# A change to a kernel

A Trainium2 kernel in Tile. Each change is traced through the code before it is run; then its result is given, and at the end why.

## The inputs

From the reference program:

~~~python
kernel_name = 'mk_metaformer_d2_conv_nhwc384_6d6eed'
~~~

The reference program's inputs, by name, type and shape:

~~~text
x: float32 [4, 32, 32, 384]
L0_conv_qkv_w: float32 [1152, 384]
L0_conv_gp_w: float32 [48, 384]
L0_conv_proj_w: float32 [384, 384]
L0_ffn_gate_w: float32 [384, 4]
L0_ffn_gate_b: float32 [4]
L0_ffn_w1: float32 [4, 384, 1536]
L0_ffn_b1: float32 [4, 1536]
L0_ffn_w2: float32 [4, 1536, 384]
L0_ffn_b2: float32 [4, 384]
L1_conv_Wv: float32 [384, 384]
L1_conv_Wa: float32 [972, 384]
L1_conv_Wo: float32 [384, 384]
L1_ffn_c_fc_1: float32 [1536, 32]
L1_ffn_c_fc_2: float32 [1, 12]
L1_ffn_c_proj_1: float32 [32, 1536]
L1_ffn_c_proj_2: float32 [12, 1]
~~~

## The kernel

This version passes the check below. Parts that the changes do not touch are left out, as marked.

~~~python
from contextlib import ExitStack
import concourse.bass as bass
import concourse.tile as tile
from concourse import mybir
from concourse.masks import make_identity
from concourse._compat import with_exitstack
FP = mybir.dt.float32
AF = mybir.ActivationFunctionType
ALU = mybir.AluOpType
AX = mybir.AxisListType
PSUM = bass.MemoryType.PSUM
P = 128
B, IMG, C = 4, 32, 384
NTOK = IMG * IMG
NB = NTOK // P
NT = B * NB
KC = C // P
NH, HD = 12, 32
NG, TOPK = 48, 96
GW = 4 * NG
NE, HID = 4, 1536
NF = HID // P
TAKEN = -3.0e38
QK_SCALE = HD ** -0.5
class Net:
    def __init__(self, tc, cpool, small):
        self.tc, self.nc, self.cpool, self.small = tc, tc.nc, cpool, small
        nc = self.nc
        self.xs = [cpool.tile([P, NB, C], FP, name=f"x_{b}", tag=f"x_{b}") for b in range(B)]
        self.ident = cpool.tile([P, P], FP, name="ident", tag="ident")
        make_identity(nc, self.ident)
        self.eps = {}
        for key, v in (("c", 1e-6), ("t", 1e-5)):
            e = cpool.tile([P, 1], FP, name=f"eps_{key}", tag=f"eps_{key}")
            nc.gpsimd.memset(e, v)
            self.eps[key] = e
    def x(self, i):
        return self.xs[i // NB][:, i % NB, :]
    def ln_stats(self, tiles, key):
        nc, n = self.nc, len(tiles)
        mv = self.small.tile([P, NT, 2], FP, name="ln_mv", tag="ln_mv")
        rs = self.small.tile([P, NT], FP, name="ln_rs", tag="ln_rs")
        for t, i in enumerate(tiles):
            st = self.small.tile([P, 6], FP, name="ln_st", tag="ln_st", bufs=4)
            nc.vector.bn_stats(st, self.x(i))
            nc.vector.bn_aggr(mv[:, t, :], st)
        nc.scalar.activation(rs[:, :n], mv[:, :n, 1], AF.Sqrt, bias=self.eps[key])
        nc.vector.reciprocal(rs[:, :n], rs[:, :n])
        return mv, rs
    def ln_apply(self, xn, i, t, mv, rs):
        self.nc.vector.tensor_scalar(
            xn, self.x(i), mv[:, t, 0:1], rs[:, t : t + 1], ALU.subtract, ALU.mult
        )
    def transposed(self, pool, tag, xn, out, copy):
        ps = pool.tile([P, 512], FP, name="ps_tr", tag=tag)
        for c in range(KC):
            self.nc.tensor.transpose(ps[:, c * P : (c + 1) * P], xn[:, c * P : (c + 1) * P], self.ident)
        copy(out, ps[:, :C].rearrange("p (c t) -> p c t", c=KC))
def attention(net, qkv_wT, gpT, proj_wT):
    tc, nc = net.tc, net.nc
    AHEAD = 6
    with ExitStack() as ctx:
        const = ctx.enter_context(tc.tile_pool(name="at_const", bufs=1))
        big = ctx.enter_context(tc.tile_pool(name="at_big", bufs=1))
        work = ctx.enter_context(tc.tile_pool(name="at_work", bufs=2))
        ep = ctx.enter_context(tc.tile_pool(name="at_e", bufs=NB + AHEAD))
        pp = ctx.enter_context(tc.tile_pool(name="at_p", bufs=4))
        tiny = ctx.enter_context(tc.tile_pool(name="at_tiny", bufs=6))
        ps_s = ctx.enter_context(tc.tile_pool(name="at_ps_s", bufs=2, space=PSUM))
        ps_t = ctx.enter_context(tc.tile_pool(name="at_ps_t", bufs=3, space=PSUM))
        ps_o = ctx.enter_context(tc.tile_pool(name="at_ps_o", bufs=1, space=PSUM))
        wqkv = const.tile([P, KC, 3 * C], FP, name="wqkv")
        nc.scalar.dma_start(out=wqkv, in_=qkv_wT.rearrange("(k p) o -> p k o", p=P))
        gpbd = const.tile([P, KC, GW], FP, name="gpbd")
        nc.gpsimd.memset(gpbd, 0.0)
        for j in range(4):
            nc.scalar.dma_start(
# ... lines 78 to 80 left out
        wproj = const.tile([P, KC, C], FP, name="wproj")
        nc.scalar.dma_start(out=wproj, in_=proj_wT.rearrange("(k p) o -> p k o", p=P))
        ones = const.tile([P, P], FP, name="ones")
        nc.gpsimd.memset(ones, 1.0)
        first = const.tile([P, NH, NG], FP, name="first")
# ... lines 86 to 89 left out
        hsel = const.tile([2 * NG, 2], FP, name="hsel")
# ... lines 91 to 99 left out
        qmbd = const.tile([P, KC, GW], FP, name="qmbd")
        nc.gpsimd.memset(qmbd, 0.0)
        def linear(ps, lhsT, rhs):
            for k in range(KC):
                nc.tensor.matmul(ps, lhsT=lhsT(k), rhs=rhs(k), start=k == 0, stop=k == KC - 1)
        for b in range(B):
            tiles = list(range(b * NB, (b + 1) * NB))
            mv, rs = net.ln_stats(tiles, "c")
            xnT = big.tile([P, KC, NTOK], FP, name="xnT", tag="xnT")
            for t, i in enumerate(tiles):
                xn = work.tile([P, C], FP, name="xn", tag="xn")
                net.ln_apply(xn, i, t, mv, rs)
                net.transposed(ps_t, "pt", xn, xnT[:, :, t * P : (t + 1) * P], nc.scalar.copy)
            qT = big.tile([P, KC, NTOK], FP, name="qT", tag="qT")
            kT = big.tile([P, KC, NTOK], FP, name="kT", tag="kT")
            v = big.tile([P, NB, C], FP, name="v", tag="v")
            for half in range(2):
                cols = slice(half * 512, half * 512 + 512)
                for c in range(KC):
                    for out, base, copy in ((qT, 0, nc.scalar.copy), (kT, C, nc.vector.tensor_copy)):
                        ps = ps_t.tile([P, 512], FP, name="ps_qk", tag="pt")
# ... lines 121 to 124 left out
            for t in range(NB):
                tok = slice(t * P, (t + 1) * P)
                gw = ep.tile([P, 1024], FP, name="gw", tag="e")
# ... lines 128 to 130 left out
                ):
                    ps = ps_t.tile([P, 512], FP, name="ps_qv", tag="pt")
# ... lines 133 to 135 left out
                gs = ps_s.tile([P, 1024], FP, name="gs", tag="s")
# ... lines 137 to 144 left out
                mx = tiny.tile([P, KC, 4], FP, name="g_max", tag="g_max")
# ... lines 146 to 159 left out
            for c in range(KC):
                cols = slice(c * GW, (c + 1) * GW)
                qs = ps_s.tile([P, 1024], FP, name="qsum", tag="s")
# ... lines 163 to 172 left out
                rc = tiny.tile([P, GW], FP, name="rcount", tag="rcount", bufs=1)
# ... lines 174 to 178 left out
            col = tiny.tile([P, NB, NH], FP, name="col", tag="col", bufs=2)
            def topk(t):
                c, r = t // 2, (t % 2) * 2 * NG
                ps = ps_s.tile([P, 1024], FP, name="ps_qm", tag="s")
# ... lines 183 to 188 left out
                given = work.tile([2 * NG, NTOK], FP, name="tk_given", tag="tk_given", bufs=1)
                left = work.tile([2 * NG, NTOK], FP, name="tk_left", tag="tk_left", bufs=1)
                nc.vector.tensor_scalar(given, ps[: 2 * NG, :], 0.0, None, ALU.add)
                yield
                for n in range(TOPK // 8):
                    src = given if n == 0 else left
                    m8 = tiny.tile([2 * NG, 8], FP, name="tk_max", tag="tk_max")
# ... lines 196 to 199 left out
                cp = ps_t.tile([P, 512], FP, name="ps_col", tag="pt")
# ... lines 201 to 208 left out
            def softmax(h, es):
                c, rows = h // 4, slice(32 * (h % 4), 32 * (h % 4) + 32)
                for n in range(NB):
                    ps = ps_s.tile([P, 1024], FP, name="ps_s", tag="s")
# ... lines 213 to 218 left out
                    nmx = tiny.tile([P, 1], FP, name="nmx", tag="nmx")
                    nc.vector.tensor_reduce(nmx, ps, AX.X, ALU.max, negate=True)
                    bias = tiny.tile([P, 1], FP, name="bias", tag="bias")
                    nc.vector.tensor_scalar(bias, nmx, QK_SCALE, None, ALU.mult)
                    e = ep.tile([P, 1024], FP, name="e", tag="e")
                    z = tiny.tile([P, 1], FP, name="z", tag="z")
                    nc.scalar.activation(e, ps, AF.Exp, bias=bias, scale=QK_SCALE, accum_out=z)
                    rz = tiny.tile([P, 1], FP, name="rz", tag="rz")
# ... lines 227 to 230 left out
            def values(h, es, oT, steps, ahead):
                c, j = h // 4, h % 4
                po = ps_o.tile([P, 512], FP, name="ps_o", tag="o")
                def weigh(m, wv, pts):
                    for half in range(2):
                        nc.tensor.matmul(
                            po[32 * half : 32 * half + 32, :], lhsT=wv, rhs=pts[half],
                            start=m == 0, stop=m == NB - 1,
                        )
                held = None
                for m in range(NB):
                    pts = []
                    s2 = tiny.tile([P, 2], FP, name="s2", tag="s2")
                    for half in range(2):
                        ps = ps_t.tile([P, 512], FP, name="ps_p", tag="pt")
# ... lines 246 to 250 left out
                        pT = pp.tile([P, 512], FP, name="pT", tag="pT")
# ... lines 252 to 254 left out
                    d = tiny.tile([P, 1], FP, name="d", tag="d")
# ... lines 256 to 258 left out
                    wv = tiny.tile([P, HD], FP, name="wv", tag="wv")
                    nc.gpsimd.tensor_scalar(
                        wv, v[:, m, h * HD : (h + 1) * HD], d, cm, ALU.mult, ALU.mult
                    )
                    if m >= NB - AHEAD:
                        next(ahead, None)
                    if held:
                        weigh(*held)
                    held = m, wv, pts
                    next(steps, None)
                weigh(*held)
                for half, copy in enumerate((nc.scalar.copy, nc.vector.tensor_copy)):
                    copy(
                        oT[32 * j : 32 * j + 32, c, half * 512 : half * 512 + 512],
                        po[32 * half : 32 * half + 32, :],
                    )
            oT = big.tile([P, KC, NTOK], FP, name="oT", tag="xnT")
            steps = topk(0)
            es = []
            for _ in softmax(0, es):
                next(steps, None)
            for h in range(NH):
                if h % 2 == 0:
                    for _ in steps:
                        pass
                    steps = topk(h // 2 + 1) if h + 2 < NH else iter(())
                nxt = []
                ahead = softmax(h + 1, nxt) if h + 1 < NH else iter(())
                values(h, es, oT, steps, ahead)
                for _ in ahead:
                    pass
                es = nxt
            for t, i in enumerate(tiles):
                ps = ps_t.tile([P, 512], FP, name="ps_proj", tag="pt")
                linear(
                    ps[:, :C], lambda k: oT[:, k, t * P : (t + 1) * P], lambda k: wproj[:, k, :]
                )
                nc.vector.tensor_tensor(net.x(i), net.x(i), ps[:, :C], ALU.add)
def experts(net, gate_w, gate_b, w1, b1, w2, b2):
    tc, nc = net.tc, net.nc
    TB = 512
    with ExitStack() as ctx:
        const = ctx.enter_context(tc.tile_pool(name="ex_const", bufs=1))
        wp1 = ctx.enter_context(tc.tile_pool(name="ex_w1", bufs=2))
        wp2 = ctx.enter_context(tc.tile_pool(name="ex_w2", bufs=5))
        work = ctx.enter_context(tc.tile_pool(name="ex_work", bufs=2))
        hp = ctx.enter_context(tc.tile_pool(name="ex_h", bufs=14))
        ps_h = ctx.enter_context(tc.tile_pool(name="ex_ps_h", bufs=3, space=PSUM))
        ps_y = ctx.enter_context(tc.tile_pool(name="ex_ps_y", bufs=3, space=PSUM))
        ps_g = ctx.enter_context(tc.tile_pool(name="ex_ps_g", bufs=1, space=PSUM))
        def weights(e):
            a = wp1.tile([P, KC, HID], FP, name="w1", tag="w1")
            nc.sync.dma_start(out=a, in_=w1[e].rearrange("(k p) f -> p k f", p=P))
            c = []
            for n in range(3):
                t = wp2.tile([P, 4, C], FP, name="w2", tag="w2")
                nc.sync.dma_start(
                    out=t, in_=w2[e, n * 512 : (n + 1) * 512].rearrange("(k p) o -> p k o", p=P)
                )
                c.append(t)
            return a, c
        wgate = const.tile([P, KC, NE], FP, name="wgate")
        nc.scalar.dma_start(out=wgate, in_=gate_w.rearrange("(k p) e -> p k e", p=P))
        bgate = const.tile([P, NE], FP, name="bgate")
        nc.scalar.dma_start(out=bgate, in_=gate_b.partition_broadcast(P))
        b1r = const.tile([NE * NF, P], FP, name="b1r")
        nc.scalar.dma_start(out=b1r, in_=b1.rearrange("e (f p) -> (e f) p", p=P))
        bias2 = const.tile([P, NE, C], FP, name="bias2")
        nc.scalar.dma_start(out=bias2, in_=b2.partition_broadcast(P))
        ready = weights(0)
        bias1 = const.tile([P, NE * NF], FP, name="bias1")
        ps = ps_h.tile([P, 512], FP, name="ps_b1", tag="h")
        nc.tensor.transpose(ps[:, : NE * NF], b1r, net.ident[: NE * NF, : NE * NF])
        nc.vector.tensor_copy(bias1, ps[:, : NE * NF])
        mv, rs = net.ln_stats(range(NT), "t")
        xnT = const.tile([P, KC, NT * P], FP, name="xnT")
        pg = ps_g.tile([P, NT, NE], FP, name="ps_g")
        for i in range(NT):
            xn = work.tile([P, C], FP, name="xn", tag="xn")
            net.ln_apply(xn, i, i, mv, rs)
            net.transposed(
                ps_h, "h", xn, xnT[:, :, i * P : (i + 1) * P],
                nc.scalar.copy if i % 2 else nc.vector.tensor_copy,
            )
            for k in range(KC):
                nc.tensor.matmul(
                    pg[:, i, :], lhsT=xnT[:, k, i * P : (i + 1) * P], rhs=wgate[:, k, :],
                    start=k == 0, stop=k == KC - 1,
                )
        prob = const.tile([P, NT, NE], FP, name="prob")
        one = const.tile([P, NT], FP, name="one")
        wide = [P, NT, NE]
        nc.vector.tensor_tensor(prob, pg, bgate.unsqueeze(1).to_broadcast(wide), ALU.add)
        nc.vector.tensor_reduce(one, prob, AX.X, ALU.max)
        nc.vector.tensor_tensor(prob, prob, one.unsqueeze(2).to_broadcast(wide), ALU.subtract)
        nc.scalar.activation(prob, prob, AF.Exp)
        nc.vector.tensor_reduce(one, prob, AX.X, ALU.add)
        nc.vector.reciprocal(one, one)
        nc.vector.tensor_tensor(prob, prob, one.unsqueeze(2).to_broadcast(wide), ALU.mult)
        share = const.tile([P, NT, NE], FP, name="share")
        beats = const.tile([P, NT], FP, name="beats")
        better = const.tile([P, NT], FP, name="better")
        for e in range(NE):
            others = [f for f in range(NE) if f != e]
            for n, f in enumerate(others):
                nc.vector.tensor_tensor(
                    better if n == 0 else beats, prob[:, :, f], prob[:, :, e],
                    ALU.is_ge if f < e else ALU.is_gt,
                )
                if n:
                    nc.vector.tensor_tensor(better, better, beats, ALU.add)
            nc.vector.tensor_scalar(better, better, 1.5, None, ALU.is_lt)
            nc.vector.tensor_tensor(share[:, :, e], prob[:, :, e], better, ALU.mult)
        nc.vector.tensor_reduce(one, share, AX.X, ALU.add)
        nc.vector.tensor_scalar(one, one, 1e-9, None, ALU.add)
        nc.vector.reciprocal(one, one)
        nc.vector.tensor_tensor(share, share, one.unsqueeze(2).to_broadcast(wide), ALU.mult)
        for e in range(NE):
            wa, wb = ready
            for n in range(NT * P // TB):
                hs = []
                for f in range(NF):
                    ps = ps_h.tile([P, TB], FP, name="ps_h", tag="h")
                    for k in range(KC):
                        nc.tensor.matmul(
                            ps, lhsT=wa[:, k, f * P : (f + 1) * P], rhs=xnT[:, k, n * TB : (n + 1) * TB],
                            start=k == 0, stop=k == KC - 1,
                        )
                    h = hp.tile([P, TB], FP, name="h", tag="h")
                    nc.scalar.activation(h, ps, AF.Gelu, bias=bias1[:, e * NF + f : e * NF + f + 1])
                    hs.append(h)
                for t in range(TB // P):
                    i = n * (TB // P) + t
                    ps = ps_y.tile([P, C], FP, name="ps_y", tag="y")
                    for f in range(NF):
                        nc.tensor.matmul(
                            ps, lhsT=hs[f][:, t * P : (t + 1) * P], rhs=wb[f // 4][:, f % 4, :],
                            start=f == 0, stop=f == NF - 1,
                        )
                    m = share[:, i, e : e + 1]
                    nc.vector.scalar_tensor_tensor(net.x(i), bias2[:, e, :], m, net.x(i), ALU.mult, ALU.add)
                    nc.vector.scalar_tensor_tensor(net.x(i), ps, m, net.x(i), ALU.mult, ALU.add)
                if n == 0 and e + 1 < NE:
                    ready = weights(e + 1)
def outlook(net, WvT, WaT, WoT):
    tc, nc = net.tc, net.nc
    K2 = 9
    AW = K2 * K2 * NH
    HW_ = AW // 2
    ND = 25
    PAD = IMG + 4
    DCH = 10
    with ExitStack() as ctx:
        const = ctx.enter_context(tc.tile_pool(name="ol_const", bufs=1))
        big = ctx.enter_context(tc.tile_pool(name="ol_big", bufs=1))
        ap_ = ctx.enter_context(tc.tile_pool(name="ol_attn", bufs=9))
        work = ctx.enter_context(tc.tile_pool(name="ol_work", bufs=2))
        prods = ctx.enter_context(tc.tile_pool(name="ol_prod", bufs=4))
        ps_m = ctx.enter_context(tc.tile_pool(name="ol_ps_m", bufs=2, space=PSUM))
        ps_a = ctx.enter_context(tc.tile_pool(name="ol_ps_a", bufs=1, space=PSUM))
        ps_c = ctx.enter_context(tc.tile_pool(name="ol_ps_c", bufs=1, space=PSUM))
        ps_b = ctx.enter_context(tc.tile_pool(name="ol_ps_b", bufs=3, space=PSUM))
        wv = const.tile([P, KC, C], FP, name="wv")
        nc.sync.dma_start(out=wv, in_=WvT.rearrange("(k p) o -> p k o", p=P))
        wa = const.tile([P, KC, AW], FP, name="wa")
        nc.sync.dma_start(out=wa, in_=WaT.rearrange("(k p) o -> p k o", p=P))
        wo = const.tile([P, KC, C], FP, name="wo")
        nc.sync.dma_start(out=wo, in_=WoT.rearrange("(k p) o -> p k o", p=P))
        zeros = const.tile([P, ND * NH], FP, name="zeros")
        nc.gpsimd.memset(zeros, 0.0)
        shift = {}
        for dy in (-1, 0, 1):
            for dx in (-1, 0, 1):
                for s in (0,) if dy == 0 else (0, -dy):
                    m = const.tile([P, P], FP, name=f"shift_{dy}_{dx}_{s}", tag=f"shift_{dy}_{dx}_{s}")
                    nc.gpsimd.memset(m, 0.0)
                    nc.gpsimd.affine_select(
                        out=m, in_=m, compare_op=ALU.not_equal, fill=1.0,
                        base=IMG * dy + dx + P * s, pattern=[[-1, P]], channel_multiplier=1,
                    )
                    if dx:
                        edge = 0 if dx == 1 else IMG - 1
                        nc.gpsimd.memset(m.rearrange("p (r x) -> p r x", x=IMG)[:, :, edge : edge + 1], 0.0)
                    shift[dy, dx, s] = m
        spread = const.tile([DCH * NH, DCH * NH, HD], FP, name="spread")
        nc.vector.tensor_copy(
            spread,
            net.ident[: DCH * NH, : DCH * NH].unsqueeze(2).to_broadcast([DCH * NH, DCH * NH, HD]),
        )
        vpad = const.tile([P, KC, PAD, PAD], FP, name="vpad")
        nc.vector.memset(vpad, 0.0)
        mv, rs = net.ln_stats(range(NT), "c")
        for b in range(B):
            xnT = big.tile([P, KC, NTOK], FP, name="xnT", tag="xnT")
            for t in range(NB):
                i = b * NB + t
                xn = work.tile([P, C], FP, name="xn", tag="xn")
                net.ln_apply(xn, i, i, mv, rs)
                net.transposed(ps_m, "m", xn, xnT[:, :, t * P : (t + 1) * P], nc.scalar.copy)
            attn = []
            for t in range(NB):
                pa = ps_a.tile([P, 2, 512], FP, name="ps_a", tag="a")
                for hh in range(2):
                    for k in range(KC):
                        nc.tensor.matmul(
                            pa[:, hh, :HW_], lhsT=xnT[:, k, t * P : (t + 1) * P],
                            rhs=wa[:, k, hh * HW_ : (hh + 1) * HW_], start=k == 0, stop=k == KC - 1,
                        )
                a = ap_.tile([P, K2, K2, NH], FP, name="attn", tag="attn")
                for hh in range(2):
                    heads = slice(6 * hh, 6 * hh + 6)
                    mx = work.tile([P, K2, 6], FP, name="a_max", tag="a_max")
                    given = pa[:, hh, :HW_].rearrange("p (a q h) -> p a q h", a=K2, q=K2)
                    nc.vector.tensor_reduce(mx, given.rearrange("p a q h -> p a h q"), AX.X, ALU.max)
                    nc.vector.tensor_tensor(
                        a[:, :, :, heads], given,
                        mx.unsqueeze(2).to_broadcast([P, K2, K2, 6]), ALU.subtract,
                    )
                flat = a.rearrange("p a q h -> p (a q h)")
                nc.scalar.activation(flat, flat, AF.Exp, scale=QK_SCALE)
                sm = work.tile([P, K2, NH], FP, name="a_sum", tag="a_sum")
                nc.vector.tensor_reduce(sm, a.rearrange("p a q h -> p a h q"), AX.X, ALU.add)
                nc.vector.reciprocal(sm, sm)
                nc.gpsimd.tensor_tensor(a, a, sm.unsqueeze(2).to_broadcast([P, K2, K2, NH]), ALU.mult)
                attn.append(a)
            for c in range(KC):
                for half in range(2):
                    ps = ps_m.tile([P, 512], FP, name="ps_v", tag="m")
                    for k in range(KC):
                        nc.tensor.matmul(
                            ps, lhsT=wv[:, k, c * P : (c + 1) * P],
                            rhs=xnT[:, k, half * 512 : half * 512 + 512], start=k == 0, stop=k == KC - 1,
                        )
                    nc.scalar.copy(
                        vpad[:, c, 2 + 16 * half : 18 + 16 * half, 2 : 2 + IMG],
                        ps.rearrange("p (y x) -> p y x", x=IMG),
                    )
            for half in range(2):
                cos = []
                for t in range(4 * half, 4 * half + 4):
                    pc = ps_c.tile([P, 512], FP, name="ps_c", tag="c")
# ... lines 500 to 515 left out
                    co = work.tile([P, ND * NH], FP, name="co", tag="co", bufs=5)
                    nc.scalar.copy(co, pc[:, : ND * NH])
                    cos.append(co)
                coT = work.tile([DCH * NH, 3, 512], FP, name="coT", tag="coT")
                for ch in range(3):
                    n = min(DCH, ND - DCH * ch) * NH
                    ps = ps_m.tile([P, 512], FP, name="ps_ct", tag="m")
# ... lines 523 to 528 left out
                y = work.tile([P, KC, 512], FP, name="y", tag="y")
                for c in range(KC):
                    acc = y[:, c, :].rearrange("p (y x) -> p y x", x=IMG)
                    for d in range(ND):
                        ch, l = d // DCH, d % DCH
                        n = min(DCH, ND - DCH * ch) * NH
                        ps = ps_b.tile([P, 512], FP, name="ps_b", tag="b")
# ... lines 536 to 545 left out
                        pr = prods.tile([P, 512], FP, name="prod", tag="prod")
                        nc.vector.tensor_tensor(pr.rearrange("p (y x) -> p y x", x=IMG), ps3, src, ALU.mult)
                        nc.gpsimd.tensor_tensor(y[:, c, :], y[:, c, :], pr, ALU.add)
                for t in range(4):
                    i = b * NB + 4 * half + t
                    ps = ps_m.tile([P, 512], FP, name="ps_wo", tag="m")
# ... lines 552 to 557 left out
def kron_ffn(net, fc1T, fc2, proj1T, proj2, out):
    tc, nc = net.tc, net.nc
    A, K = 32, 12
    TB = 512
    with ExitStack() as ctx:
        const = ctx.enter_context(tc.tile_pool(name="kf_const", bufs=1))
        work = ctx.enter_context(tc.tile_pool(name="kf_work", bufs=3))
        hp = ctx.enter_context(tc.tile_pool(name="kf_h", bufs=4))
        ps_h = ctx.enter_context(tc.tile_pool(name="kf_ps_h", bufs=3, space=PSUM))
        ps_y = ctx.enter_context(tc.tile_pool(name="kf_ps_y", bufs=2, space=PSUM))
        ps_m = ctx.enter_context(tc.tile_pool(name="kf_ps_m", bufs=3, space=PSUM))
        wf = const.tile([A, HID], FP, name="wf")
        nc.sync.dma_start(out=wf, in_=fc1T)
        wp = const.tile([P, NF, A], FP, name="wp")
        nc.sync.dma_start(out=wp, in_=proj1T.rearrange("(f p) a -> p f a", p=P))
        f2 = const.tile([P, K], FP, name="f2")
        nc.sync.dma_start(out=f2, in_=fc2.rearrange("a b -> (a b)").partition_broadcast(P))
        p2 = const.tile([P, K], FP, name="p2")
        nc.sync.dma_start(out=p2, in_=proj2.rearrange("a b -> (a b)").partition_broadcast(P))
        wide = [P, A, K]
        mv, rs = net.ln_stats(range(NT), "t")
        for n in range(NT * P // TB):
            pt = ps_m.tile([P, 512], FP, name="ps_x", tag="m")
            for t in range(TB // P):
                i = n * (TB // P) + t
                xn = work.tile([P, C], FP, name="xn", tag="xn")
                net.ln_apply(xn, i, i, mv, rs)
                xn3 = xn.rearrange("p (a k) -> p a k", k=K)
                nc.gpsimd.tensor_tensor(xn3, xn3, f2.unsqueeze(1).to_broadcast(wide), ALU.mult)
                xr = work.tile([P, A], FP, name="xr", tag="xr")
                nc.vector.tensor_reduce(xr, xn3, AX.X, ALU.add)
                nc.tensor.transpose(pt[:A, t * P : (t + 1) * P], xr, net.ident)
            xrT = work.tile([A, TB], FP, name="xrT", tag="xrT")
            nc.vector.tensor_copy(xrT, pt[:A, :])
            py = ps_y.tile([P, TB], FP, name="ps_y", tag="y")
            for f in range(NF):
                ps = ps_h.tile([P, TB], FP, name="ps_h", tag="h")
                nc.tensor.matmul(ps, lhsT=wf[:, f * P : (f + 1) * P], rhs=xrT, start=True, stop=True)
                h = hp.tile([P, TB], FP, name="h", tag="h")
                nc.scalar.activation(h, ps, AF.Gelu)
                nc.tensor.matmul(py[:A, :], lhsT=wp[:, f, :], rhs=h, start=f == 0, stop=f == NF - 1)
            yT = work.tile([A, TB], FP, name="yT", tag="yT")
            nc.vector.tensor_copy(yT, py[:A, :])
            po = ps_m.tile([P, 512], FP, name="ps_yt", tag="m")
            for t in range(TB // P):
                i = n * (TB // P) + t
                nc.tensor.transpose(po[:, t * A : (t + 1) * A], yT[:, t * P : (t + 1) * P], net.ident[:A, :A])
                o = work.tile([P, C], FP, name="o", tag="o")
                nc.vector.tensor_tensor(
                    o.rearrange("p (a k) -> p a k", k=K),
                    po[:, t * A : (t + 1) * A].unsqueeze(2).to_broadcast(wide),
                    p2.unsqueeze(1).to_broadcast(wide), ALU.mult,
                )
                nc.gpsimd.tensor_tensor(o, o, net.x(i), ALU.add)
                nc.sync.dma_start(out=out[i * P : (i + 1) * P, :], in_=o)
@with_exitstack
def metaformer_kernel(
    ctx: ExitStack,
    tc: tile.TileContext,
    x, qkv_wT, gpT, proj_wT, gate_w, gate_b, w1, b1, w2, b2,
    WvT, WaT, WoT, fc1T, fc2, proj1T, proj2, out,
):
    cpool = ctx.enter_context(tc.tile_pool(name="cpool", bufs=1))
    small = ctx.enter_context(tc.tile_pool(name="small", bufs=2))
    net = Net(tc, cpool, small)
    for b in range(B):
        for half in range(2):
            tiles = slice(4 * half, 4 * half + 4)
            r = b * NTOK + half * 512
            tc.nc.sync.dma_start(
                out=net.xs[b][:, tiles, :], in_=x[r : r + 512, :].rearrange("(t p) c -> p t c", p=P)
            )
    attention(net, qkv_wT, gpT, proj_wT)
    experts(net, gate_w, gate_b, w1, b1, w2, b2)
    outlook(net, WvT, WaT, WoT)
    kron_ffn(net, fc1T, fc2, proj1T, proj2, out)
def laid_out(i):
    import numpy as np
    a = {k: np.asarray(v) for k, v in i.items()}
    wa = a["L1_conv_Wa"].reshape(2, 6, 9, 9, C)
    return {
        "x": a["x"].reshape(-1, C),
        "qkv_wT": a["L0_conv_qkv_w"].T,
        "gpT": a["L0_conv_gp_w"].reshape(NH, NG, HD).transpose(0, 2, 1).reshape(NH * HD, NG),
        "proj_wT": a["L0_conv_proj_w"].T,
        "gate_w": a["L0_ffn_gate_w"],
        "gate_b": a["L0_ffn_gate_b"],
        "w1": a["L0_ffn_w1"],
        "b1": a["L0_ffn_b1"],
        "w2": a["L0_ffn_w2"],
        "b2": a["L0_ffn_b2"],
        "WvT": a["L1_conv_Wv"].T,
        "WaT": wa.transpose(0, 2, 3, 1, 4).reshape(-1, C).T,
        "WoT": a["L1_conv_Wo"].T,
        "fc1T": a["L1_ffn_c_fc_1"].T,
        "fc2": a["L1_ffn_c_fc_2"],
        "proj1T": a["L1_ffn_c_proj_1"].T,
        "proj2": a["L1_ffn_c_proj_2"],
    }
def kernel(**inputs):
    import numpy as np
    import concourse.bacc as bacc
    from concourse.bass_utils import run_bass_kernel_spmd
    nc = bacc.Bacc("TRN2", target_bir_lowering=False, num_devices=1)
    arrays, args = {}, []
    for name, a in laid_out(inputs).items():
        a = np.ascontiguousarray(a)
        arrays[f"in_{name}_dram"] = a
        args.append(
            nc.dram_tensor(f"in_{name}_dram", a.shape, mybir.dt.from_np(a.dtype), kind="ExternalInput").ap()
        )
    args.append(nc.dram_tensor("out_dram", (NT * P, C), FP, kind="ExternalOutput").ap())
    with tile.TileContext(nc) as tc:
        metaformer_kernel(tc, *args)
    r = run_bass_kernel_spmd(nc, [arrays], core_ids=[0])
    return r.results[0]["out_dram"].reshape(B, IMG, IMG, C)
~~~

## The check

Each version is built for the chip and then run in the instruction-level simulator with its race detector on. The run must end, and the outputs must be finite and agree with the reference within bounds. A version can fail by a data race, a semaphore race, a deadlock, NaN or inf, wrong values, a read of memory that it has not written, or a refusal by the build. The simulator fills memory that was never written with NaN and refuses most reads of bytes that still belong to an earlier tile. Tile gives a tile its slot at its first write; tiles of one tag take their slots in the order in which the code first writes them, while other ready work may be reordered; a deadlock over slots is found when the kernel is built.

## Change 1, to the kernel above

~~~diff
--- before.py
+++ after.py
@@ -22,6 +22,8 @@
 NF = HID // P
 TAKEN = -3.0e38
 QK_SCALE = HD ** -0.5
+XB = 512
+NXB = (2 * NT * P + NE * (XB - 1)) // XB
 class Net:
     def __init__(self, tc, cpool, small):
         self.tc, self.nc, self.cpool, self.small = tc, tc.nc, cpool, small
@@ -34,6 +36,16 @@
             e = cpool.tile([P, 1], FP, name=f"eps_{key}", tag=f"eps_{key}")
             nc.gpsimd.memset(e, v)
             self.eps[key] = e
+    def slots(self, dram):
+        self.xg = dram.tile([NXB * XB, C], FP, name="xg")
+        self.yg = dram.tile([NXB * XB, C], FP, name="yg")
+        none = self.cpool.tile([P, C], FP, name="none", tag="none")
+        self.nc.gpsimd.memset(none, 0.0)
+        n = NXB * XB // P
+        self.nc.sync.dma_start(
+            out=self.xg.rearrange("(t p) c -> p t c", p=P),
+            in_=none.unsqueeze(1).to_broadcast([P, n, C]),
+        )
     def x(self, i):
         return self.xs[i // NB][:, i % NB, :]
     def ln_stats(self, tiles, key):
@@ -294,55 +306,59 @@
                     ps[:, :C], lambda k: oT[:, k, t * P : (t + 1) * P], lambda k: wproj[:, k, :]
                 )
                 nc.vector.tensor_tensor(net.x(i), net.x(i), ps[:, :C], ALU.add)
-def experts(net, gate_w, gate_b, w1, b1, w2, b2):
+def experts(net, gate_w, gate_b, wup, wdown):
     tc, nc = net.tc, net.nc
-    TB = 512
+    TB, NBLK, NSLOT = XB, NXB, NXB * XB
+    TT = TB // P
+    BIG = float(4 * NSLOT)
+    I32 = mybir.dt.int32
     with ExitStack() as ctx:
         const = ctx.enter_context(tc.tile_pool(name="ex_const", bufs=1))
         wp1 = ctx.enter_context(tc.tile_pool(name="ex_w1", bufs=2))
-        wp2 = ctx.enter_context(tc.tile_pool(name="ex_w2", bufs=5))
-        work = ctx.enter_context(tc.tile_pool(name="ex_work", bufs=2))
+        wp2 = ctx.enter_context(tc.tile_pool(name="ex_w2", bufs=2))
+        work = ctx.enter_context(tc.tile_pool(name="ex_work", bufs=4))
+        blk = ctx.enter_context(tc.tile_pool(name="ex_blk", bufs=2))
         hp = ctx.enter_context(tc.tile_pool(name="ex_h", bufs=14))
         ps_h = ctx.enter_context(tc.tile_pool(name="ex_ps_h", bufs=3, space=PSUM))
         ps_y = ctx.enter_context(tc.tile_pool(name="ex_ps_y", bufs=3, space=PSUM))
         ps_g = ctx.enter_context(tc.tile_pool(name="ex_ps_g", bufs=1, space=PSUM))
-        def weights(e):
-            a = wp1.tile([P, KC, HID], FP, name="w1", tag="w1")
-            nc.sync.dma_start(out=a, in_=w1[e].rearrange("(k p) f -> p k f", p=P))
-            c = []
-            for n in range(3):
-                t = wp2.tile([P, 4, C], FP, name="w2", tag="w2")
-                nc.sync.dma_start(
-                    out=t, in_=w2[e, n * 512 : (n + 1) * 512].rearrange("(k p) o -> p k o", p=P)
-                )
-                c.append(t)
-            return a, c
+        xg, yg = net.xg, net.yg
         wgate = const.tile([P, KC, NE], FP, name="wgate")
         nc.scalar.dma_start(out=wgate, in_=gate_w.rearrange("(k p) e -> p k e", p=P))
         bgate = const.tile([P, NE], FP, name="bgate")
         nc.scalar.dma_start(out=bgate, in_=gate_b.partition_broadcast(P))
-        b1r = const.tile([NE * NF, P], FP, name="b1r")
-        nc.scalar.dma_start(out=b1r, in_=b1.rearrange("e (f p) -> (e f) p", p=P))
-        bias2 = const.tile([P, NE, C], FP, name="bias2")
-        nc.scalar.dma_start(out=bias2, in_=b2.partition_broadcast(P))
-        ready = weights(0)
-        bias1 = const.tile([P, NE * NF], FP, name="bias1")
-        ps = ps_h.tile([P, 512], FP, name="ps_b1", tag="h")
-        nc.tensor.transpose(ps[:, : NE * NF], b1r, net.ident[: NE * NF, : NE * NF])
-        nc.vector.tensor_copy(bias1, ps[:, : NE * NF])
+        ones = const.tile([P, P], FP, name="ones")
+        nc.gpsimd.memset(ones, 1.0)
+        before = const.tile([P, P], FP, name="before")
+        nc.gpsimd.affine_select(
+            out=before, in_=ones, compare_op=ALU.is_ge, fill=0.0,
+            base=-1, pattern=[[1, P]], channel_multiplier=-1,
+        )
+        NSTEP = NT * P // TB
+        steps = const.tile([P, NE, NSTEP], FP, name="steps")
+        nc.gpsimd.iota(
+            steps, pattern=[[0, NE], [TB, NSTEP]], base=0, channel_multiplier=0,
+            allow_small_or_imprecise_dtypes=True,
+        )
+        number = const.tile([P, NBLK], FP, name="number")
+        nc.gpsimd.iota(
+            number, pattern=[[1, NBLK]], base=0, channel_multiplier=0,
+            allow_small_or_imprecise_dtypes=True,
+        )
+        lane = const.tile([P, 1], FP, name="lane")
+        nc.gpsimd.iota(
+            lane, pattern=[[0, 1]], base=0, channel_multiplier=1, allow_small_or_imprecise_dtypes=True,
+        )
         mv, rs = net.ln_stats(range(NT), "t")
-        xnT = const.tile([P, KC, NT * P], FP, name="xnT")
         pg = ps_g.tile([P, NT, NE], FP, name="ps_g")
         for i in range(NT):
             xn = work.tile([P, C], FP, name="xn", tag="xn")
             net.ln_apply(xn, i, i, mv, rs)
-            net.transposed(
-                ps_h, "h", xn, xnT[:, :, i * P : (i + 1) * P],
-                nc.scalar.copy if i % 2 else nc.vector.tensor_copy,
-            )
+            xnT = work.tile([P, KC, P], FP, name="xnT", tag="xnT")
+            net.transposed(ps_h, "h", xn, xnT, nc.scalar.copy if i % 2 else nc.vector.tensor_copy)
             for k in range(KC):
                 nc.tensor.matmul(
-                    pg[:, i, :], lhsT=xnT[:, k, i * P : (i + 1) * P], rhs=wgate[:, k, :],
+                    pg[:, i, :], lhsT=xnT[:, k, :], rhs=wgate[:, k, :],
                     start=k == 0, stop=k == KC - 1,
                 )
         prob = const.tile([P, NT, NE], FP, name="prob")
@@ -356,6 +372,7 @@
         nc.vector.reciprocal(one, one)
         nc.vector.tensor_tensor(prob, prob, one.unsqueeze(2).to_broadcast(wide), ALU.mult)
         share = const.tile([P, NT, NE], FP, name="share")
+        sel = const.tile([P, NT, NE], FP, name="sel")
         beats = const.tile([P, NT], FP, name="beats")
         better = const.tile([P, NT], FP, name="better")
         for e in range(NE):
@@ -367,39 +384,131 @@
                 )
                 if n:
                     nc.vector.tensor_tensor(better, better, beats, ALU.add)
-            nc.vector.tensor_scalar(better, better, 1.5, None, ALU.is_lt)
-            nc.vector.tensor_tensor(share[:, :, e], prob[:, :, e], better, ALU.mult)
+            nc.vector.tensor_scalar(sel[:, :, e], better, 1.5, None, ALU.is_lt)
+        nc.vector.tensor_tensor(share, prob, sel, ALU.mult)
         nc.vector.tensor_reduce(one, share, AX.X, ALU.add)
         nc.vector.tensor_scalar(one, one, 1e-9, None, ALU.add)
         nc.vector.reciprocal(one, one)
         nc.vector.tensor_tensor(share, share, one.unsqueeze(2).to_broadcast(wide), ALU.mult)
-        for e in range(NE):
-            wa, wb = ready
-            for n in range(NT * P // TB):
-                hs = []
+        run = [const.tile([P, NT, NE], FP, name=f"run_{n}", tag=f"run_{n}") for n in range(2)]
+        src, d = sel, 1
+        while d < NT:
+            dst = run[0] if src is not run[0] else run[1]
+            nc.vector.tensor_copy(dst[:, :d, :], src[:, :d, :])
+            nc.vector.tensor_tensor(dst[:, d:, :], src[:, d:, :], src[:, : NT - d, :], ALU.add)
+            src, d = dst, 2 * d
+        pos = src
+        count = pos[:, NT - 1, :]
+        pc = ps_h.tile([P, 512], FP, name="ps_count", tag="h")
+        nc.tensor.matmul(pc[:, :NE], lhsT=before, rhs=count, start=True, stop=True)
+        nc.tensor.matmul(pc[:, NE : 2 * NE], lhsT=ones, rhs=count, start=True, stop=True)
+        counts = const.tile([P, 2 * NE], FP, name="counts")
+        nc.vector.tensor_copy(counts, pc[:, : 2 * NE])
+        fills = const.tile([P, NE, NSTEP], FP, name="fills")
+        nc.vector.tensor_tensor(
+            fills, counts[:, NE:].unsqueeze(2).to_broadcast([P, NE, NSTEP]), steps, ALU.is_gt
+        )
+        blocks = const.tile([P, NE], FP, name="blocks")
+        nc.vector.tensor_reduce(blocks, fills, AX.X, ALU.add)
+        ends = const.tile([P, NE], FP, name="ends")
+        nc.vector.tensor_copy(ends[:, 0:1], blocks[:, 0:1])
+        for e in range(1, NE):
+            nc.vector.tensor_tensor(ends[:, e : e + 1], ends[:, e - 1 : e], blocks[:, e : e + 1], ALU.add)
+        base = const.tile([P, NE], FP, name="base")
+        nc.vector.tensor_tensor(base, ends, blocks, ALU.subtract)
+        nc.vector.tensor_scalar(base, base, float(TB), -1.0, ALU.mult, ALU.add)
+        nc.vector.tensor_tensor(base, base, counts[:, :NE], ALU.add)
+        nc.vector.tensor_tensor(pos, pos, base.unsqueeze(1).to_broadcast(wide), ALU.add)
+        past = const.tile([P, NBLK, NE - 1], FP, name="past")
+        nc.vector.tensor_tensor(
+            past, number.unsqueeze(2).to_broadcast([P, NBLK, NE - 1]),
+            ends[:, : NE - 1].unsqueeze(1).to_broadcast([P, NBLK, NE - 1]), ALU.is_ge,
+        )
+        owner = const.tile([P, NBLK], FP, name="owner")
+        nc.vector.tensor_reduce(owner, past, AX.X, ALU.add)
+        nc.vector.tensor_scalar(owner, owner, float(P), lane, ALU.mult, ALU.add)
+        rows = const.tile([P, NBLK], I32, name="rows")
+        nc.vector.tensor_copy(rows, owner)
+        part = const.tile([P, NT, NE], FP, name="part")
+        slot = [const.tile([P, NT], FP, name=f"slot_{n}", tag=f"slot_{n}") for n in range(2)]
+        weight = [const.tile([P, NT], FP, name=f"weight_{n}", tag=f"weight_{n}") for n in range(2)]
+        index = [const.tile([P, NT], I32, name=f"index_{n}", tag=f"index_{n}") for n in range(2)]
+        nc.vector.tensor_scalar(part, pos, -1.0, BIG, ALU.mult, ALU.add)
+        nc.vector.tensor_tensor(part, part, sel, ALU.mult)
+        nc.vector.tensor_reduce(slot[0], part, AX.X, ALU.max)
+        nc.vector.tensor_scalar(slot[0], slot[0], -1.0, BIG, ALU.mult, ALU.add)
+        nc.vector.tensor_tensor(part, pos, sel, ALU.mult)
+        nc.vector.tensor_reduce(slot[1], part, AX.X, ALU.max)
+        for n in range(2):
+            nc.vector.tensor_copy(index[n], slot[n])
+            nc.vector.tensor_tensor(part, pos, slot[n].unsqueeze(2).to_broadcast(wide), ALU.is_equal)
+            nc.vector.tensor_tensor(part, part, share, ALU.mult)
+            nc.vector.tensor_reduce(weight[n], part, AX.X, ALU.add)
+        sent = []
+        for i in range(NT):
+            xn = work.tile([P, C], FP, name="xs", tag="xn")
+            net.ln_apply(xn, i, i, mv, rs)
+            for n in range(2):
+                s = nc.gpsimd.indirect_dma_start(
+                    out=xg[:, :], out_offset=bass.IndirectOffsetOnAxis(ap=index[n][:, i : i + 1], axis=0),
+                    in_=xn, in_offset=None,
+                )
+                for o in sent:
+                    tc.declare_no_dep(s.ins, o, reason="slots of tokens are distinct")
+                sent.append(s.ins)
+        def weights(n):
+            up = wp1.tile([P, KC * HID + NF], FP, name="up", tag="up")
+            down = wp2.tile([P, NF * C + C], FP, name="down", tag="down")
+            for t, w in ((up, wup), (down, wdown)):
+                nc.gpsimd.indirect_dma_start(
+                    out=t, out_offset=None, in_=w,
+                    in_offset=bass.IndirectOffsetOnAxis(ap=rows[:, n : n + 1], axis=0),
+                )
+            return up, down
+        for n in range(NBLK):
+            up, down = weights(n)
+            xb = blk.tile([P, TT, C], FP, name="xb", tag="xb")
+            nc.sync.dma_start(
+                out=xb, in_=xg[n * TB : (n + 1) * TB, :].rearrange("(t p) c -> p t c", p=P)
+            )
+            xbT = blk.tile([P, KC, TB], FP, name="xbT", tag="xbT")
+            for t in range(TT):
+                net.transposed(
+                    ps_h, "h", xb[:, t, :], xbT[:, :, t * P : (t + 1) * P],
+                    nc.scalar.copy if t % 2 else nc.vector.tensor_copy,
+                )
+            hs = []
+            for f in range(NF):
+                ps = ps_h.tile([P, TB], FP, name="ps_h", tag="h")
+                for k in range(KC):
+                    o = k * HID + f * P
+                    nc.tensor.matmul(
+                        ps, lhsT=up[:, o : o + P], rhs=xbT[:, k, :], start=k == 0, stop=k == KC - 1,
+                    )
+                h = hp.tile([P, TB], FP, name="h", tag="h")
+                nc.scalar.activation(h, ps, AF.Gelu, bias=up[:, KC * HID + f : KC * HID + f + 1])
+                hs.append(h)
+            for t in range(TT):
+                ps = ps_y.tile([P, C], FP, name="ps_y", tag="y")
                 for f in range(NF):
-                    ps = ps_h.tile([P, TB], FP, name="ps_h", tag="h")
-                    for k in range(KC):
-                        nc.tensor.matmul(
-                            ps, lhsT=wa[:, k, f * P : (f + 1) * P], rhs=xnT[:, k, n * TB : (n + 1) * TB],
-                            start=k == 0, stop=k == KC - 1,
-                        )
-                    h = hp.tile([P, TB], FP, name="h", tag="h")
-                    nc.scalar.activation(h, ps, AF.Gelu, bias=bias1[:, e * NF + f : e * NF + f + 1])
-                    hs.append(h)
-                for t in range(TB // P):
-                    i = n * (TB // P) + t
-                    ps = ps_y.tile([P, C], FP, name="ps_y", tag="y")
-                    for f in range(NF):
-                        nc.tensor.matmul(
-                            ps, lhsT=hs[f][:, t * P : (t + 1) * P], rhs=wb[f // 4][:, f % 4, :],
-                            start=f == 0, stop=f == NF - 1,
-                        )
-                    m = share[:, i, e : e + 1]
-                    nc.vector.scalar_tensor_tensor(net.x(i), bias2[:, e, :], m, net.x(i), ALU.mult, ALU.add)
-                    nc.vector.scalar_tensor_tensor(net.x(i), ps, m, net.x(i), ALU.mult, ALU.add)
-                if n == 0 and e + 1 < NE:
-                    ready = weights(e + 1)
+                    nc.tensor.matmul(
+                        ps, lhsT=hs[f][:, t * P : (t + 1) * P], rhs=down[:, f * C : (f + 1) * C],
+                        start=f == 0, stop=f == NF - 1,
+                    )
+                y = work.tile([P, C], FP, name="y", tag="y")
+                nc.vector.tensor_tensor(y, ps, down[:, NF * C :], ALU.add)
+                r = n * TB + t * P
+                nc.sync.dma_start(out=yg[r : r + P, :], in_=y)
+        for i in range(NT):
+            for n in range(2):
+                y = work.tile([P, C], FP, name="yt", tag="y")
+                nc.gpsimd.indirect_dma_start(
+                    out=y, out_offset=None, in_=yg[:, :],
+                    in_offset=bass.IndirectOffsetOnAxis(ap=index[n][:, i : i + 1], axis=0),
+                )
+                nc.vector.scalar_tensor_tensor(
+                    net.x(i), y, weight[n][:, i : i + 1], net.x(i), ALU.mult, ALU.add
+                )
 def outlook(net, WvT, WaT, WoT):
     tc, nc = net.tc, net.nc
     K2 = 9
@@ -447,13 +556,13 @@
         )
         vpad = const.tile([P, KC, PAD, PAD], FP, name="vpad")
         nc.vector.memset(vpad, 0.0)
-        mv, rs = net.ln_stats(range(NT), "c")
         for b in range(B):
+            mv, rs = net.ln_stats(range(b * NB, (b + 1) * NB), "c")
             xnT = big.tile([P, KC, NTOK], FP, name="xnT", tag="xnT")
             for t in range(NB):
                 i = b * NB + t
                 xn = work.tile([P, C], FP, name="xn", tag="xn")
-                net.ln_apply(xn, i, i, mv, rs)
+                net.ln_apply(xn, i, t, mv, rs)
                 net.transposed(ps_m, "m", xn, xnT[:, :, t * P : (t + 1) * P], nc.scalar.copy)
             attn = []
             for t in range(NB):
@@ -614,11 +723,12 @@
 def metaformer_kernel(
     ctx: ExitStack,
     tc: tile.TileContext,
-    x, qkv_wT, gpT, proj_wT, gate_w, gate_b, w1, b1, w2, b2,
+    x, qkv_wT, gpT, proj_wT, gate_w, gate_b, wup, wdown,
     WvT, WaT, WoT, fc1T, fc2, proj1T, proj2, out,
 ):
     cpool = ctx.enter_context(tc.tile_pool(name="cpool", bufs=1))
     small = ctx.enter_context(tc.tile_pool(name="small", bufs=2))
+    dram = ctx.enter_context(tc.tile_pool(name="dram", bufs=1, space=bass.MemoryType.DRAM))
     net = Net(tc, cpool, small)
     for b in range(B):
         for half in range(2):
@@ -627,14 +737,27 @@
             tc.nc.sync.dma_start(
                 out=net.xs[b][:, tiles, :], in_=x[r : r + 512, :].rearrange("(t p) c -> p t c", p=P)
             )
+    net.slots(dram)
     attention(net, qkv_wT, gpT, proj_wT)
-    experts(net, gate_w, gate_b, w1, b1, w2, b2)
+    experts(net, gate_w, gate_b, wup, wdown)
     outlook(net, WvT, WaT, WoT)
     kron_ffn(net, fc1T, fc2, proj1T, proj2, out)
 def laid_out(i):
     import numpy as np
     a = {k: np.asarray(v) for k, v in i.items()}
     wa = a["L1_conv_Wa"].reshape(2, 6, 9, 9, C)
+    up = np.concatenate(
+        [
+            a["L0_ffn_w1"].reshape(NE, KC, P, HID).transpose(0, 2, 1, 3).reshape(NE, P, -1),
+            a["L0_ffn_b1"].reshape(NE, NF, P).transpose(0, 2, 1),
+        ], axis=2,
+    )
+    down = np.concatenate(
+        [
+            a["L0_ffn_w2"].reshape(NE, NF, P, C).transpose(0, 2, 1, 3).reshape(NE, P, -1),
+            np.broadcast_to(a["L0_ffn_b2"][:, None, :], (NE, P, C)),
+        ], axis=2,
+    )
     return {
         "x": a["x"].reshape(-1, C),
         "qkv_wT": a["L0_conv_qkv_w"].T,
@@ -642,10 +765,8 @@
         "proj_wT": a["L0_conv_proj_w"].T,
         "gate_w": a["L0_ffn_gate_w"],
         "gate_b": a["L0_ffn_gate_b"],
-        "w1": a["L0_ffn_w1"],
-        "b1": a["L0_ffn_b1"],
-        "w2": a["L0_ffn_w2"],
-        "b2": a["L0_ffn_b2"],
+        "wup": up.reshape(NE * P, -1),
+        "wdown": down.reshape(NE * P, -1),
         "WvT": a["L1_conv_Wv"].T,
         "WaT": wa.transpose(0, 2, 3, 1, 4).reshape(-1, C).T,
         "WoT": a["L1_conv_Wo"].T,
~~~

### Trace

1. Hunks in order.
   - Constants `XB`, `NXB`.
   - `Net.slots`: DRAM tiles `xg`, `yg`, SBUF tile `none`, one zero-fill DMA.
   - `experts` head: pools `ex_w2` 2, `ex_work` 4, new `ex_blk`; constants `ones`, `before`, `steps`, `number`, `lane`.
   - Gate loop: `xnT` becomes a rotating work tile.
   - Routing: `sel`, prefix sums `run`, `counts`, `blocks`, `ends`, `base`, `pos`, `owner`, `rows`, `slot`, `index`, `weight`.
   - Scatter into `xg` with `declare_no_dep`; weight gathers; 19 block trips; `yg` stores; gathers back into `net.x(i)`.
   - `outlook`: statistics per batch.
   - Entry and `laid_out`: DRAM pool, `wup`, `wdown`.

2. Block count. `NXB` = (2·4096 + 4·511)//512 = 10236//512 = 19, so `NSLOT` = 9728. The counts of the four experts sum to 8192, and each ceil adds at most 511 rows, so at most floor(10236/512) = 19 blocks are needed. No slot exceeds 9727.

3. SBUF in `experts`, bytes per partition.
   - `up` is (3·1536+12)·4 = 18480, padded to 18496, twice: 36992. `down` is 4992·4 = 19968, twice: 39936.
   - Work has three tags (`xn`, `xnT`, `y`) of 1536, four each: 18432. `blk` is 2·(6144+6144) = 24576. `h` is 14·2048 = 28672. These sum to 148608.
   - Constants come to about 6304. `cpool` is 49152+512+64+1536 = 51264, `small` 896.
   - The total is 207072, against about 208 KiB. It fits.

4. Does `none` (1536 bytes more) break the other layers?
   - `attention`, visible tiles: const 25888, big 49152, work 11264, `e` 57344, `pT` 8192, tiny about 4032, together 155872. With 52160 outside that is 208032, leaving about 4,800. Some lines there are left out, so this sum covers printed tiles only.
   - `outlook`: const 60688, big 12288, attn 9·3904 = 35136, work 35072, prods 8192, together 151376; with 52160 it is 203536. It fits.
   - PSUM in `experts` is 3+3+1 = 7 banks.

5. Who writes `xg` before `xb` reads it? `out=self.xg.rearrange("(t p) c -> p t c", p=P)` writes 128·76 = 9728 rows, all of it, from `none`, zeroed by `memset(none, 0.0)`. The source repeats with step 0, which the Trainium skill allows for a source. Unfilled padding slots therefore hold zeros, and Gelu of the bias stays finite.

6. Prefix sums by hand. d=1: `src` is `sel`, `dst` is `run[0]`; d=2 goes to `run[1]`; d=4 `run[0]`; d=8 `run[1]`; d=16 `run[0]`; d=32 stops. Each trip writes `[:d]` and `[d:]`, covering all 32 tiles, and never writes its own source. `count` at tile 31 is each lane's total.

7. `before`: the condition is -1 - k + m >= 0, so 1 where m > k. With lhsT this gives, for lane m, the sum over lanes below m. `ones` gives totals on all lanes. Both groups use one bank: does the second `start=True` spoil the first? The Trainium skill's PSUM page says it clears bits over the bank, not data, and the first group is a single finished matmul. Both results survive.

8. `fills` compares count with 0, 512, ..., 3584. Count 513 gives 2 and count 4096 gives 8, which is the ceil. `base` = (ends - blocks)·512 - 1 + earlier lanes. Adding the inclusive count makes the first token of an expert land on its block start. The in-place write of `pos` follows the matmul read of `count`; Tile tracks that overlap.

9. Slots. Rank under 1.5, with `is_ge` for f < e and `is_gt` otherwise, marks exactly two experts even on ties. `slot[0]` = BIG - max((BIG - pos)·sel) = the smaller position, with BIG = 38912, exact in fp32. `slot[1]` is the larger. Could an unselected expert have an equal `pos`, for example start-1 against a full predecessor? Yes, but `part*share` multiplies by zero there. Weights are right. Each expert has its own range and each token its own rank, so slots are distinct.

10. `owner`: block number >= ends[0..2] is counted, giving 0..3; surplus blocks get 3, a valid expert. `owner*128 + lane` is at most 511, inside `wup` and `wdown`. The int32 copy holds integers. The iota values are integers at most 3584.

11. Weight layout. `up` row e·128+p holds k·1536+f, then 12 biases. The matmul uses `o = k * HID + f * P`, and the bias column is `KC * HID + f`. `down` uses f·384 and the tail `NF * C`, of length 384. All match `laid_out`, and the argument order matches the dictionary order.

12. Scatters. 64 indirect DMAs write `xg` with dependencies between them waived. The DMA page of the Trainium skill says that nothing orders DMAs across the 16 engines but a wait on the completion semaphore, so with those waits waived here disjointness must carry it; step 9 gives it, within one DMA and between DMAs. Does each still follow the zero fill? Only members of `sent` are waived, so the fill dependency remains. The `xb` read is also not waived against any scatter. The actual rows do not overlap.

13. Slots and order in the block loop. `up`/`down` for n=2 wait for block 0's readers; at n=18 they wait for block 16. Gathers depend on `rows`, not on later work, so no cycle. `hs` holds 12 of 14 slots. `ps_h` rotates 3 and each tile is copied out before it returns. A `y` slot returns after its store to `yg`.

14. Return. Stores cover r = 0 .. 18·512+384 in 128-row steps: all 9728 rows of `yg`. Gathers read `yg[:, :]`, so they follow the stores by Tile's tracking. Then `x += y*weight` for n=0 and 1, with y including b2: the same formula as before, with different summation order.

15. `outlook`: per-batch `ln_stats` fills indices 0..7, and `ln_apply` now uses `t`. Batch b's rows are changed only in trip b, after its statistics are read. `small` has 2 slots. This closes.

16. Operand rules: GpSimd touches SBUF and DRAM only, and in the changed code DVE inputs all start at partition 0. `tensor_scalar` mixes an immediate with the [P,1] `lane`. No PSUM input appears twice in one instruction.

17. Forecast: no fault followed from the printed lines. The riskiest new access is the set of unordered scatters into `xg`, closed by the distinct slots from `nc.vector.tensor_tensor(pos, pos, base.unsqueeze(1).to_broadcast(wide), ALU.add)`. What remains is the builder's handling of the waiver and the narrow space in `attention`. A pass is expected.

Verdict before the run: it passes the check (chance of passing: 75 in 100).

### Result

The version passed the check. It also gave the right result on a Trainium2 chip.

## Why change 1 passed

A near version produced NaN or inf:

~~~text
NonfiniteError: xg_17127 has 174336 nan elements, 88.671875%
~~~

From that version to this one:

~~~diff
--- before.py
+++ after.py
@@ -23,4 +23,6 @@
 TAKEN = -3.0e38
 QK_SCALE = HD ** -0.5
+XB = 512
+NXB = (2 * NT * P + NE * (XB - 1)) // XB
 class Net:
     def __init__(self, tc, cpool, small):
@@ -35,4 +37,14 @@
             nc.gpsimd.memset(e, v)
             self.eps[key] = e
+    def slots(self, dram):
+        self.xg = dram.tile([NXB * XB, C], FP, name="xg")
+        self.yg = dram.tile([NXB * XB, C], FP, name="yg")
+        none = self.cpool.tile([P, C], FP, name="none", tag="none")
+        self.nc.gpsimd.memset(none, 0.0)
+        n = NXB * XB // P
+        self.nc.sync.dma_start(
+            out=self.xg.rearrange("(t p) c -> p t c", p=P),
+            in_=none.unsqueeze(1).to_broadcast([P, n, C]),
+        )
     def x(self, i):
         return self.xs[i // NB][:, i % NB, :]
@@ -297,8 +309,6 @@
 def experts(net, gate_w, gate_b, wup, wdown):
     tc, nc = net.tc, net.nc
-    TB = 512
+    TB, NBLK, NSLOT = XB, NXB, NXB * XB
     TT = TB // P
-    NBLK = (2 * NT * P + NE * (TB - 1)) // TB
-    NSLOT = NBLK * TB
     BIG = float(4 * NSLOT)
     I32 = mybir.dt.int32
@@ -310,10 +320,8 @@
         blk = ctx.enter_context(tc.tile_pool(name="ex_blk", bufs=2))
         hp = ctx.enter_context(tc.tile_pool(name="ex_h", bufs=14))
-        dram = ctx.enter_context(tc.tile_pool(name="ex_dram", bufs=1, space=bass.MemoryType.DRAM))
         ps_h = ctx.enter_context(tc.tile_pool(name="ex_ps_h", bufs=3, space=PSUM))
         ps_y = ctx.enter_context(tc.tile_pool(name="ex_ps_y", bufs=3, space=PSUM))
         ps_g = ctx.enter_context(tc.tile_pool(name="ex_ps_g", bufs=1, space=PSUM))
-        xg = dram.tile([NSLOT, C], FP, name="xg")
-        yg = dram.tile([NSLOT, C], FP, name="yg")
+        xg, yg = net.xg, net.yg
         wgate = const.tile([P, KC, NE], FP, name="wgate")
         nc.scalar.dma_start(out=wgate, in_=gate_w.rearrange("(k p) e -> p k e", p=P))
@@ -721,4 +729,5 @@
     cpool = ctx.enter_context(tc.tile_pool(name="cpool", bufs=1))
     small = ctx.enter_context(tc.tile_pool(name="small", bufs=2))
+    dram = ctx.enter_context(tc.tile_pool(name="dram", bufs=1, space=bass.MemoryType.DRAM))
     net = Net(tc, cpool, small)
     for b in range(B):
@@ -729,4 +738,5 @@
                 out=net.xs[b][:, tiles, :], in_=x[r : r + 512, :].rearrange("(t p) c -> p t c", p=P)
             )
+    net.slots(dram)
     attention(net, qkv_wT, gpT, proj_wT)
     experts(net, gate_w, gate_b, wup, wdown)
~~~

Scattering routed tokens into fixed 512-row blocks leaves padding rows that no token fills. Yet each block trip loads all of its rows with `out=xb, in_=xg[n * TB : (n + 1) * TB, :].rearrange("(t p) c -> p t c", p=P)`. This could break most easily.

The protection is in `slots`: `none` is cleared by `memset(none, 0.0)`. One DMA then writes it over all 9728 rows of `xg`, as 128 lanes times 76. `net.slots(dram)` runs before `attention`. The scatters waive dependencies only among members of `sent`, so the fill stays ordered before them.

The near version allocated `xg = dram.tile([NSLOT, C], FP, name="xg")` inside `experts` and had no fill. Its message fits one block read: 174336 / 0.88671875 = 196608 = 512·384 elements, and 174336 / 384 = 454. So 454 rows were unwritten and 58 scattered, likely the partly filled last block of an expert.

The rule, that never-written memory is NaN, comes from the stated check and the message. What the near version would do on a chip is not run. The unordered scatters rest on distinct slots from expert ranges and prefix sums.

The trace in hindsight. The forecast was right. Step 5 decided it: the zero fill covers all 9728 rows before `xb` is read. Step 12 correctly limited the waiver to the scatters.

Step 4 is false in "const 60688": with each tile padded to 32 bytes it is 60704, since `wa` takes 11680 and `zeros` 1216. Hence "151376" is 151392 and "203536" is 203552; the printed tiles still fit. Its `attention` sum, with about 4,800 left, recounts correctly.

Step 4 rested on left-out lines in `attention` and `outlook`; step 15 partly did, as the `ps_wo` write is unprinted. The pass settles the space doubt and the checker's handling of the waiver; the chip result was right too.

To carry over. When tokens are scattered into padded blocks that are later read whole, check that an ordered write covers every padding row of the DRAM buffer before the first block read, and that any waived scatter order rests on distinct rows.
